# A change to a kernel

A Trainium2 kernel in raw Bass. Each change is traced through the code before it is run; then its result is given, and at the end why.

## The inputs

From the reference program:

~~~python
kernel_name = 'mk_seq_postln_d1_jaxref_r8_5413f3'
~~~

The reference program's inputs, by name, type and shape:

~~~text
L0_attn_x: float32 [4, 1024, 256]
L0_attn_Wq: float32 [256, 2048]
L0_attn_bq: float32 [2048]
L0_attn_Wk: float32 [256, 2048]
L0_attn_bk: float32 [2048]
L0_attn_Wv: float32 [256, 2048]
L0_attn_bv: float32 [2048]
L0_attn_Wo: float32 [2048, 256]
L0_attn_bo: float32 [256]
L0_ffn_w_gate: int8 [256, 1024]
L0_ffn_w_up: int8 [256, 1024]
L0_ffn_w_down: int8 [1024, 256]
L0_ffn_s_gate: float32 [1024]
L0_ffn_s_up: float32 [1024]
L0_ffn_s_down: float32 [256]
~~~

## The kernel

This version passes the check below. Parts that the changes do not touch are left out, as marked.

~~~python
import numpy as np
import concourse.bass as bass
from concourse import mybir
F32, F32R, BF16, I8 = mybir.dt.float32, mybir.dt.float32r, mybir.dt.bfloat16, mybir.dt.int8
ACT, ALU, AX = mybir.ActivationFunctionType, mybir.AluOpType, mybir.AxisListType
B, N, DIM = 4, 1024, 256
H, D = 16, 128
P = 128
KT = DIM // P
NT = N // P
GQ = 512
TPG = GQ // P
HEADS = B * H
PAIRS = HEADS // 2
INTER = 1024
JT = INTER // P
FG = B * N // GQ
SCALE = D ** -0.5
EPS = 1e-5
MASKED = -1e38
WQKV = 3 * KT * P
def layer(nc, x_rows, x_cols, w_heads, bias_qk, bias_v, wo_heads, bias_o, wg8, wu8, wd8, s_gate, s_up,
          s_down, rope_cos, rope_sin, ident_in, mask_in, out):
    def sb(name, shape, dt=F32):
        return nc.alloc_sbuf_tensor(name, shape, dt)
    def pb(name, cols):
        return nc.alloc_psum_tensor(name, [P, cols], F32)
    def sem(name):
        return nc.alloc_semaphore(name)
    recip_d = nc.dram_tensor("recip_d", (2, GQ), F32).ap()
    attn_d = nc.dram_tensor("attn_d", (B, P, NT, DIM), F32).ap()
    xT = sb("xT", [P, 2, KT, N], F32R)
    x_raw = sb("x_raw", [P, KT, N])
# ... lines 34 to 36 left out
    W = [sb(f"W{s}", [P, 2, 2, KT, P], F32R) for s in "AB"]
    WV = sb("WV", [P, 2, KT, 2, P], F32R)
    WO = sb("WO", [P, 2, 2, DIM], F32R)
    QK = [sb(f"QK{s}", [P, 2, 2, N], F32R) for s in "AB"]
    V = [sb(f"V{s}", [P, 2, NT, 2 * P], F32R) for s in "AB"]
    OT = [sb(f"OT{s}", [P, 2, N], F32R) for s in "AB"]
    prob_at = [[P * sum(TPG * g + z + 1 for z in range(i)) for i in range(TPG + 1)] for g in range(2)]
    prob = [sb(f"prob{g}", [P, prob_at[g][TPG]]) for g in range(2)]
    PT = sb("PT", [P, 2, 2, GQ], F32R)
    resid = sb("resid", [P, 2 * NT, DIM])
    cos_t = sb("cos_t", [P, N])
    sin_t = sb("sin_t", [P, N])
    proj = sb("proj", [P, 2, GQ])
    swap = sb("swap", [P, 2, GQ])
    rot = sb("rot", [P, 4, GQ])
    norm_o = sb("norm_o", [P, 2, GQ])
    recip_b = sb("recip_b", [P, 2, GQ])
    ident = sb("ident", [P, P])
    mask_row = sb("mask_row", [P, N], BF16)
    zeros = sb("zeros", [P, GQ], BF16)
    bqk = sb("bqk", [P, 2, H])
    bias_m = sb("bias_m", [P, 2, 2])
    bias_o_m = sb("bias_o_m", [P, 2])
    bv_t = sb("bv_t", [P, H])
    neg_max = sb("neg_max", [P, NT])
    row_sum = sb("row_sum", [P, NT])
    recip = sb("recip", [P, 2, TPG])
    w8, w32 = (x_raw[:, :, :].rearrange("p t n -> p (t n)")[:, 0:3 * KT * INTER // 4].bitcast(t)
               .rearrange("p (w n) -> p w n", w=3) for t in (I8, mybir.dt.int32))
    sg_t = sb("sg_t", [P, 2, JT])
    bo_b = sb("bo_b", [P, DIM])
    sd_b = sb("sd_b", [P, DIM])
    stats = sb("stats", [P, 2, TPG, 6])
    mv = sb("mv", [P, 2, TPG, 2])
    var_eps = sb("var_eps", [P, 2, TPG])
    rstd = sb("rstd", [P, 2, TPG])
    minus_half = sb("minus_half", [P, TPG])
    S = [pb("S0", N), pb("S1", N)]
    TP = [pb("TP0", GQ), pb("TP1", GQ)]
    O = pb("O", GQ)
    PJ = pb("PJ", GQ)
    v_psum = PJ[:, :].rearrange("p (t c) -> p t c", t=2)
    consts_in, resid_in, consts_ready = (sem(n) for n in ("consts_in", "resid_in", "consts_ready"))
    W_in, x_first, x_in = sem("W_in"), sem("x_first"), sem("x_in")
    WV_in, wv_hi, wv_lo = sem("WV_in"), sem("wv_hi"), sem("wv_lo")
    attn_out, attn_in, late_in = sem("attn_out"), sem("attn_in"), sem("late_in")
    WO_in = sem("WO_in")
    w_hi, w_lo, WO_hi, WO_lo = (sem(n) for n in ("w_hi", "w_lo", "WO_hi", "WO_lo"))
    x_hi, x_lo = sem("x_hi"), sem("x_lo")
    scored, transposed, attended, chunked, v_made, wo_made = (
        sem(n) for n in ("scored", "transposed", "attended", "chunked", "v_made", "wo_made"))
    exped, pt_hi, chunk_sb, rot_hi, v_hi, o_hi = (
        sem(n) for n in ("exped", "pt_hi", "chunk_sb", "rot_hi", "v_hi", "o_hi"))
    maxed, pt_lo, cos_done, rot_done, v_lo, o_norm, recip_ok, added = (
        sem(n) for n in ("maxed", "pt_lo", "cos_done", "rot_done", "v_lo", "o_norm", "recip_ok", "added"))
    bias_at, bias_o_at, o_biased = sem("bias_at"), sem("bias_o_at"), sem("o_biased")
    sin_done, rot_lo, o_lo = (sem(n) for n in ("sin_done", "rot_lo", "o_lo"))
    swapped = [sem("swapped0"), sem("swapped1")]
    recip_out = sem("recip_out")
    recip_in = [sem("recip_in0"), sem("recip_in1")]
    def n_scored(n, s):
        return 8 * n + (s + 1)
    def score_view(a, s):
        if s == TPG:
            return a.rearrange("p (b c) -> p b c", b=2)[:, :, 0:(s + 1) * P // 2]
        return a[:, 0:(s + 1) * P]
    def row_view(a, s):
        return a.rearrange("p (b c) -> p b c", b=2) if s == TPG else a
    def n_step(n, k):
        return 12 * n + (k + 1 - 8)
    def n_four(m, c):
        return 4 * m + (c + 1)
    def n_w(m, q):
        return 2 * m + (q + 1)
    def n_pair(n, par):
        return n + 2 if par == 0 else n + 1
    def n_v(n, par, i):
        return 2 * n_pair(n, par) + (i + 1)
    def n_v_all(head, par):
        return 2 * head + (4 if par == 0 else 2)
    def makes_v(n):
        return not (isinstance(n, int) and n >= HEADS - 2)
    def v_group(n, par, s):
        if isinstance(n, int) and n < 0:
            return s - 4 if s >= 4 else None
        return {5: 2 * par, 7: 2 * par + 1}.get(s) if makes_v(n) else None
    def n_x(b, half):
        return b * 2 + (half + 1)
    def qk_part(w):
        return w[:, 0:2 * KT * P].rearrange("p (q t c) -> p q t c", q=2, t=KT)
    def v_part(w):
        return w[:, :, 2 * KT * P:].rearrange("h p (t c) -> p h t c", t=KT)
    def by_head(part):
        return WV[:, part, :, :, :].rearrange("p t h c -> p h t c")
    def half_resid(b):
        return resid[:, bass.ds((b & 1) * NT, NT), :]
    def halves(a, part, half):
        return (a if part is None else a[:, part])[:, :, half * GQ:(half + 1) * GQ]
    def n_group(n, g):
        return 2 * n + (g + 1)
    def n_made(n, i):
        return 2 * (n - 2) + (i + 1)
    def n_added(n, i):
        return 2 * (n - 2) + (4 + i + 1)
    def wait(e, s, value):
        if not (isinstance(value, int) and value <= 0):
            e.wait_ge(s, value)
    def n_has(n, project):
        return project and not (isinstance(n, int) and n + 2 >= HEADS)
    def w_piece(n, s):
        return s - (4 if isinstance(n, int) and n < 0 else 2)
    def output_of(n, par, s, out_proj):
        if not out_proj:
            return None
        if par == 0:
            slots = {2: 0, 3: 1, 6: 2, 7: 3} if isinstance(n, int) and n == HEADS else {2: 0, 3: 1}
        else:
            slots = {1: 2, 2: 3}
        return (n - par, slots[s]) if s in slots else None
    def output_bank(s):
        return S[(s + 1) % 2][:, GQ:]
    def step(k):
        g, j = (1, k) if k < 8 else (0, k - 8)
        return g, j, max(0, j - TPG * g) * P
    def sequence_timelines(e, run):
        def four(first, next_x=None):
            run(first, 0, 0, True, True, True, True)
            run(first + 1, 1, 0, True, True, True, True)
            run(first + 2, 0, 1, True, True, True, True, next_x)
            run(first + 3, 1, 1, True, True, True, True, next_x)
        run(-1, 1, 1, False, False, True, False)
        run(0, 0, 0, True, False, True, False)
        run(1, 1, 0, True, True, True, False)
        run(2, 0, 1, True, True, True, True)
        run(3, 1, 1, True, True, True, True)
        with e.Fori(1, H // 4 - 1) as it:
            four(it * 4)
        with e.Fori(0, B - 1) as b:
            four(b * H + (H - 4), b + 1)
            with e.Fori(1, H // 4) as it:
                four(b * H + it * 4 + (H - 4))
        run(HEADS - 4, 0, 0, True, True, True, True)
        run(HEADS - 3, 1, 0, True, True, True, True)
        run(HEADS - 2, 0, 1, True, True, True, True)
        run(HEADS - 1, 1, 1, True, True, False, True)
        run(HEADS, 0, 0, False, True, False, True)
    free_v = [V[0][:, a, :, :].rearrange("p t d -> p (t d)") for a in range(2)]
    ffn_w = [xT[:, a, :, :].rearrange("p t n -> p (t n)") for a in range(2)] + [free_v[0]]
    x1T = [t.rearrange("p (a t q) -> p a t q", a=2, t=KT)
           for t in (free_v[1], OT[0][:, :, :].rearrange("p a n -> p (a n)"))]
    fuse = [q[:, :, :, :].rearrange("p a b n -> p (a b n)").rearrange("p (a j q) -> p a j q", a=2, q=GQ)
            for q in QK]
    fuse_f, silu = proj, swap
    down_s = norm_o[:, :, :].rearrange("p b (t c) -> p b t c", c=DIM)
    down_psum = [x[:, :].rearrange("p (t c) -> p t c", c=DIM) for x in (O, PJ)]
    x1 = rot[:, :, 0:DIM]
    w8_in, w_ready, half_in, x1_in = (sem(n) for n in ("w8_in", "w_ready", "half_in", "x1_in"))
    summed, measured, averaged, eps_in, powed = (
        [sem(f"{n}{w}") for w in (1, 2)] for n in ("summed", "measured", "averaged", "eps_in", "powed"))
    x1_done, y_done, out_done = (sem(n) for n in ("x1_done", "y_done", "out_done"))
    normalised = (x1_done, y_done)
    xt_up, xt_hi, xt_lo, gate_up, silued, fused, fuse_hi, fuse_lo, downed, down_read = (
        sem(n) for n in ("xt_up", "xt_hi", "xt_lo", "gate_up", "silued", "fused", "fuse_hi", "fuse_lo", "downed",
                         "down_read"))
    DOWN_AFTER = {0: [-2], 1: [-1], 2: [], 3: [0, 1], 4: [2], 5: [3], 6: [4], 7: [5]}
    late_rows = [p[:, 0:tiles * DIM].rearrange("p (t c) -> p t c", c=DIM) for p, tiles in ((prob[1], 12), (prob[0], 4))]
    def rows(g, t, count=1):
        if g < 2:
            held = resid[:, g * TPG + t:g * TPG + t + count, :]
        elif g < 5:
            held = late_rows[0][:, (g - 2) * TPG + t:(g - 2) * TPG + t + count, :]
        elif g == 5:
            held = late_rows[1][:, t:t + count, :]
        else:
            held = resid[:, (g - 4) * TPG + t:(g - 4) * TPG + t + count, :]
        return held.rearrange("p a c -> p (a c)")
    def groups(run):
        for g in range(FG):
            run(g, g % 2, g == 0, g < FG - 1)
    with nc.Block() as block:
        @block.sync
        def _(sp):
            for half, loaded in ((0, x_first), (1, x_in)):
                sp.dma_start(halves(x_raw, None, half), x_cols[0][:, :, half * GQ:(half + 1) * GQ].rearrange(
                    "t p n -> p t n")).then_inc(loaded, 16)
            for dst, src in ((bqk[:, :, :], bias_qk), (cos_t[:, :], rope_cos), (sin_t[:, :], rope_sin),
# ... lines 223 to 225 left out
                             (sd_b[:, :], s_down.to_broadcast([P, DIM]))):
                sp.dma_start(dst, src).then_inc(consts_in, 16)
            def run(n, par, vb, own, prev, project, out_proj, next_x=None):
                for s in range(8):
                    if project and s < 4:
                        m, c = n + 1, s
                        sp.wait_ge(chunk_sb, n_four(m, c))
                        for lo, hi in ((0, D // 2), (D // 2, 0)):
                            sp.dma_start(swap[lo:lo + D // 2, c % 2, :],
                                         proj[hi:hi + D // 2, c % 2, :]).then_inc(swapped[c % 2], 16)
                    if isinstance(n, int) and n == 0 and s == 6:
                        for b in range(2):
                            sp.dma_start(resid[:, b * NT:(b + 1) * NT, :], x_rows[b]).then_inc(resid_in, 16)
                    if isinstance(n, int) and n == HEADS - 2 and s == 0:
                        sp.wait_ge(x_lo, n_x(B - 1, 1))
                        for i, src in enumerate((wg8, wu8, wd8)):
                            sp.dma_start(w32[:, i, :], src).then_inc(w8_in, 16)
                    if prev and s in (1, 2):
                        reciprocals(n - 1, 1, s == 1)
                    if own and s in (4, 5):
                        reciprocals(n, 0, s == 4)
                    if s == 0 and par == 0 and next_x is not None:
                        sp.wait_ge(x_lo, n_x(next_x - 1, 1))
                        sp.dma_start(x_raw[:, :, :], x_cols[bass.ds(next_x, 1)].rearrange("b t p n -> p (b t) n")
                                     ).then_inc(x_in, 16)
            def reciprocals(n, g, out_part):
                if out_part:
                    sp.wait_ge(recip_ok, n_group(n, g))
                    sp.dma_start(recip_d[g].rearrange("(p t) -> p t", p=P), recip[:, g, :]
                                 ).then_inc(recip_out, 16)
                else:
                    sp.wait_ge(recip_out, 16 * n_group(n, g))
                    sp.dma_start(recip_b[:, g, :], recip_d[g:g + 1, :].to_broadcast([P, GQ])
                                 ).then_inc(recip_in[g], 16)
            sequence_timelines(sp, run)
            sp.wait_ge(transposed, n_step(HEADS, 7))
            sp.dma_start(late_rows[0][:, 0:NT, :], attn_d[1]).then_inc(late_in, 16)
            sp.dma_start(late_rows[0][:, NT:NT + TPG, :], attn_d[2][:, 0:TPG, :]).then_inc(late_in, 16)
            sp.dma_start(late_rows[1], attn_d[2][:, TPG:NT, :]).then_inc(late_in, 16)
            out_v = out.rearrange("(g t p) c -> g p t c", t=TPG, p=P)
            for g in range(FG):
                sp.wait_ge(y_done, 4 * g + 4)
                sp.dma_start(out_v[g], rows(g, 0, TPG).rearrange("p (t c) -> p t c", c=DIM)).then_inc(out_done, 16)
            sp.wait_ge(out_done, 16 * FG)
        @block.gpsimd
        def _(pool):
            def run(n, par, vb, own, prev, project, out_proj, next_x=None):
                m = n + 1
                for s in range(8):
                    if isinstance(n, int) and n == HEADS - 1 and s == 2:
                        inverse_root(0, 0)
                    if prev and par == 0 and s == 0:
                        pool.wait_ge(WO_hi, n >> 1)
                        nc.gpsimd.tensor_tensor(WO[:, :, 1, :], wo_raw[:, :, :], WO[:, :, 0, :].bitcast(F32),
                                                ALU.subtract).then_inc(WO_lo, 1)
                    if prev and s in (1, 7):
                        g = s // 4
                        q, o = (1 - par) , slice(g * GQ, (g + 1) * GQ)
                        pool.wait_ge(o_hi, n_group(n - 1, g))
                        nc.gpsimd.tensor_tensor(norm_o[:, g, :], norm_o[:, g, :],
                                                bias_o_m[:, q:q + 1].to_broadcast([P, GQ]),
                                                ALU.add).then_inc(o_biased, 1)
                        pool.wait_ge(o_biased, n_group(n - 1, g))
                        nc.gpsimd.tensor_tensor(OT[q][:, 1, o], norm_o[:, g, :], OT[q][:, 0, o].bitcast(F32),
                                                ALU.subtract).then_inc(o_lo, 1)
                    if project and 1 <= s < 5:
                        c = s - 1
                        pool.wait_ge(swapped[c % 2], 32 * (2 * m + (c // 2 + 1)))
                        half = slice((c // 2) * GQ, (c // 2 + 1) * GQ)
                        nc.gpsimd.tensor_tensor(swap[:, c % 2, :], swap[:, c % 2, :], sin_t[:, half],
                                                ALU.mult).then_inc(sin_done, 1)
                        pool.wait_ge(sin_done, n_four(m, c))
                        pool.wait_ge(cos_done, n_four(m, c))
                        nc.gpsimd.tensor_tensor(rot[:, c, :], rot[:, c, :], swap[:, c % 2, :],
                                                ALU.add).then_inc(rot_done, 1)
                    if next_x is not None and par == 0 and s in (2, 5):
                        half = s // 4
                        pool.wait_ge(x_hi, n_x(next_x, half))
                        nc.gpsimd.tensor_tensor(halves(xT, 1, half), halves(x_raw, None, half),
                                                halves(xT, 0, half).bitcast(F32), ALU.subtract).then_inc(x_lo, 1)
                    if project and 3 <= s < 7:
                        c = s - 3
                        pool.wait_ge(rot_hi, n_four(m, c))
                        half = slice((c // 2) * GQ, (c // 2 + 1) * GQ)
                        q = QK[1 - par]
                        nc.gpsimd.tensor_tensor(q[:, c % 2, 1, half], rot[:, c, :],
                                                q[:, c % 2, 0, half].bitcast(F32),
                                                ALU.subtract).then_inc(rot_lo, 1)
                    if n_has(n, project) and w_piece(n, s) in range(2):
                        w_low(n + 2, par, w_piece(n, s))
                    if par == 0 and s == 1 and own and makes_v(n):
                        pool.wait_ge(wv_hi, (n >> 1) + 2)
                        nc.gpsimd.tensor_tensor(by_head(1), wv_raw[:, :, :, :], by_head(0).bitcast(F32),
                                                ALU.subtract).then_inc(wv_lo, 1)
            def w_low(m, buf, q):
                pool.wait_ge(w_hi, n_w(m, q))
                nc.gpsimd.tensor_tensor(W[buf][:, q, 1, :, :], w_raw[:, q, :, :],
                                        W[buf][:, q, 0, :, :].bitcast(F32), ALU.subtract).then_inc(w_lo, 1)
# ... lines 324 to 329 left out
            def inverse_root(w, g):
                pool.wait_ge(eps_in[w], g + 1)
                wait(pool, normalised[w], TPG * g)
                nc.gpsimd.tensor_tensor(rstd[:, w, :], var_eps[:, w, :], minus_half[:, :], ALU.pow
                                        ).then_inc(powed[w], 1)
            sequence_timelines(pool, run)
            def group(g, par, first, more):
                for j in range(JT):
                    pool.wait_ge(fuse_hi, 8 * g + (j + 1))
                    nc.gpsimd.tensor_tensor(fuse[j % 2][:, 1, j // 2, :], fuse_f[:, j % 2, :],
                                            fuse[j % 2][:, 0, j // 2, :].bitcast(F32),
                                            ALU.subtract).then_inc(fuse_lo, 1)
                    if more and j == 1:
                        inverse_root(0, g + 1)
                    if not first and j == 4:
                        inverse_root(1, g - 1)
            groups(group)
            inverse_root(1, FG - 1)
        @block.scalar
        def _(act):
            copy = lambda o, i: nc.scalar.activation(o, i, ACT.Copy)
            act.dma_start(w_raw[:, :, :, :], qk_part(w_heads[0])).then_inc(W_in, 16)
            act.dma_start(wv_raw[:, :, :, :], v_part(w_heads[0:2])).then_inc(WV_in, 16)
            def x_high(b, half):
                if isinstance(b, int) and half == 0:
                    act.wait_ge(x_first, 16)
                else:
                    act.wait_ge(x_in, b * 16 + 16)
                copy(halves(xT, 0, half), halves(x_raw, None, half)).then_inc(x_hi, 1)
            def w_high(m, buf, q):
                act.wait_ge(W_in, 16 * (m + 1))
                copy(W[buf][:, q, 0, :, :].rearrange("p t c -> p (t c)"),
                     w_raw[:, q, :, :].rearrange("p t c -> p (t c)")).then_inc(w_hi, 1)
            def head_column(m):
                return slice(m % H, m % H + 1) if isinstance(m, int) else bass.ds(m & (H - 1), 1)
            def projection_bias(m, buf):
                nc.scalar.copy(bias_m[:, buf, :], bqk[:, :, head_column(m)].rearrange("p b h -> p (b h)")
                               ).then_inc(bias_at, 1)
            def load_w(m):
                act.wait_ge(w_lo, n_w(m - 1, 1))
                src = w_heads[m % H] if isinstance(m, int) else \
                    w_heads[bass.ds(m & (H - 1), 1), :, :].rearrange("b p n -> (b p) n")
                act.dma_start(w_raw[:, :, :, :], qk_part(src)).then_inc(W_in, 16)
            def wv_high(pair):
                act.wait_ge(WV_in, 16 * (pair + 1))
                wait(act, v_made, 4 * pair)
                copy(by_head(0), wv_raw[:, :, :, :]).then_inc(wv_hi, 1)
            def load_wv(n):
                act.wait_ge(wv_lo, (n >> 1) + 2)
                src = w_heads[(n + 4) % H:(n + 4) % H + 2] if isinstance(n, int) else \
                    w_heads.rearrange("(a h) p n -> a h p n", h=2)[bass.ds(((n >> 1) + 2) & (H // 2 - 1), 1)
                                                                   ].rearrange("a h p n -> (a h) p n")
                act.dma_start(wv_raw[:, :, :, :], v_part(src)).then_inc(WV_in, 16)
# ... lines 383 to 388 left out
            load_wv(-2)
            act.wait_ge(consts_ready, 1)
            projection_bias(0, 0)
            def run(n, par, vb, own, prev, project, out_proj, next_x=None):
                m, nxt = n + 1, 1 - par
                for s in range(8):
                    if s < 4:
                        if own:
                            softmax(n, s)
                        if project:
                            chunk_out(m, nxt, s)
                        if isinstance(n, int) and n == HEADS - 1:
                            ffn_weights(s)
                        if prev:
# ... lines 403 to 412 left out
                    if i is not None:
# ... lines 414 to 416 left out
                        copy(V[1 - vb][:, 0, 2 * i:2 * i + 2, :], v_psum).then_inc(v_hi, 1)
                    if isinstance(n, int) and n == HEADS and s == 4:
                        for t in range(TPG):
                            fixed_x1(0, t)
                    if prev and s in (0, 4):
                        g = s // 4
                        o = slice(g * GQ, (g + 1) * GQ)
                        act.wait_ge(o_norm, n_group(n - 1, g))
                        act.wait_ge(bias_o_at, n)
                        if not isinstance(n, int) or n > 2:
                            act.wait_ge(added, n_added(n, -1) if par == 0 else n_added(n - 1, 2 * g + 1))
                        nc.scalar.activation(OT[nxt][:, 0, o], norm_o[:, g, :], ACT.Identity,
                                             bias=bias_o_m[:, nxt:nxt + 1]).then_inc(o_hi, 1)
                    if isinstance(n, int) and n == HEADS and s == 5:
                        for t in range(KT):
                            x1T_high(0, 0, t)
                    if project and 3 <= s < 7:
                        c = s - 3
                        half = slice((c // 2) * GQ, (c // 2 + 1) * GQ)
                        act.wait_ge(rot_done, n_four(m, c))
                        copy(QK[nxt][:, c % 2, 0, half], rot[:, c, :]).then_inc(rot_hi, 1)
                    if n_has(n, project) and w_piece(n, s) in range(2):
                        w_high(n + 2, par, w_piece(n, s))
                    if par == 0 and s == 1 and own and makes_v(n):
                        wv_high((n >> 1) + 1)
                    if par == 0 and s == 5 and own and makes_v(n) and n_has(n + 2 if isinstance(n, int) else n, True):
                        load_wv(n)
                    if s == 5 and n_has(n, project):
                        projection_bias(n + 2, par)
                    if s == 5 and own:
                        wait(act, o_lo, n_group(n - 2, 1))
                        nc.scalar.copy(bias_o_m[:, par:par + 1], bv_t[:, head_column(n)]).then_inc(bias_o_at, 1)
                    if w_piece(n, s) == 3 and n_has(n + 1 if isinstance(n, int) else n, project):
                        load_w(n + 3)
                    if next_x is not None and par == 0 and s == 0:
# ... lines 452 to 454 left out
                    if next_x is not None and par == 1 and s == 3:
                        act.wait_ge(attn_out, next_x * 16)
                        act.dma_start(half_resid(next_x), x_rows[bass.ds(next_x, 1)].rearrange("b p t c -> (b p) t c")
                                      ).then_inc(resid_in, 16)
                    if isinstance(n, int) and n == HEADS - 2 and s == 0:
                        act.wait_ge(added, n_added(HEADS - H, 3))
                        act.dma_start(attn_d[B - 2], resid[:, 0:NT, :]).then_inc(attn_out, 16)
                    if isinstance(n, int) and n == HEADS - 2 and s == 6:
                        act.wait_ge(attn_out, 16 * B)
                        act.dma_start(resid[:, 0:NT, :], attn_d[0]).then_inc(attn_in, 16)
                    if s == 3 and par == 1 and own:
                        wait(act, WO_lo, (n - 1) >> 1)
                        pair = (n - 1) >> 1
                        src = wo_heads[pair % (H // 2)] if isinstance(n, int) else \
                            wo_heads[bass.ds(pair & (H // 2 - 1), 1), :, :].rearrange("b p n -> (b p) n")
                        act.dma_start(wo_raw[:, :, :], src.rearrange("p (h c) -> p h c", h=2)).then_inc(WO_in, 16)
                    if s == 7 and par == 1 and own:
                        wait(act, wo_made, 2 * (n - 1))
                        act.wait_ge(WO_in, 8 * (n + 1))
                        copy(WO[:, :, 0, :], wo_raw[:, :, :]).then_inc(WO_hi, 1)
            def probs_hi(n, k):
                g, j, c0 = step(k)
                act.wait_ge(transposed, n_step(n, k))
                wait(act, attended, n_step(n, k) - 2)
                copy(PT[:, k % 2, 0, c0:], TP[k % 2][:, c0:]).then_inc(pt_hi, 1)
            def softmax(n, s):
                g, i, cols = s // TPG, s % TPG, (s + 1) * P
                act.wait_ge(maxed, n_scored(n, s))
                wait(act, recip_ok, n_group(n - 1, g))
                row = prob[g][:, prob_at[g][i]:prob_at[g][i] + cols]
                nc.scalar.activation(row, row, ACT.Exp, bias=neg_max[:, s:s + 1], scale=-1.0,
                                     accum_out=row_sum[:, s:s + 1]).then_inc(exped, 1)
            def chunk_out(m, m_par, c):
                act.wait_ge(chunked, n_four(m, c))
                act.wait_ge(bias_at, m + 1)
                wait(act, rot_done, n_four(m, c) - 2)
                nc.scalar.activation(proj[:, c % 2, :], S[c % 2][:, GQ:], ACT.Identity,
                                     bias=bias_m[:, m_par, c % 2:c % 2 + 1],
                                     scale=SCALE if c % 2 == 0 else 1.0).then_inc(chunk_sb, 1)
            def ffn_weights(piece):
                i, cols = piece // 2, slice((piece % 2) * INTER, (piece % 2 + 1) * INTER)
                act.wait_ge(w8_in, 48)
                act.wait_ge(chunked, n_four(HEADS - 1, 3))
                copy(ffn_w[i][:, cols], w8[:, i, cols]).then_inc(w_ready, 1)
            def fixed_x1(g, t):
                act.wait_ge(x1_done, TPG * g + (t + 1))
                wait(act, xt_up, 2 * g)
                copy(x1[:, t, :], rows(g, t)).then_inc(x1_in, 1)
            def x1T_high(g, par, t):
                act.wait_ge(xt_up, KT * g + (t + 1))
                copy(x1T[par][:, 0, t, :], TP[t][:, :]).then_inc(xt_hi, 1)
            sequence_timelines(act, run)
# ... lines 507 to 518 left out
                    if more and j == 6:
                        for t in range(KT):
                            x1T_high(g + 1, 1 - par, t)
            groups(group)
        @block.vector
        def _(dve):
            sub = lambda o, a, b: nc.vector.tensor_tensor(o, a, b, ALU.subtract)
            dve.wait_ge(w_hi, 1)
            sub(W[0][:, 0, 1, :, :], w_raw[:, 0, :, :], W[0][:, 0, 0, :, :].bitcast(F32)).then_inc(w_lo, 1)
            for half in range(2):
                dve.wait_ge(x_hi, half + 1)
                sub(halves(xT, 1, half), halves(x_raw, None, half), halves(xT, 0, half).bitcast(F32)
                    ).then_inc(x_lo, 1)
                if half == 0:
                    dve.wait_ge(w_hi, 2)
                    sub(W[0][:, 1, 1, :, :], w_raw[:, 1, :, :], W[0][:, 1, 0, :, :].bitcast(F32)).then_inc(w_lo, 1)
                    dve.wait_ge(wv_hi, 1)
                    sub(by_head(1), wv_raw[:, :, :, :], by_head(0).bitcast(F32)).then_inc(wv_lo, 1)
            dve.wait_ge(consts_in, 16 * 10)
            nc.vector.tensor_scalar(bqk[:, 0, :], bqk[:, 0, :], SCALE, None, ALU.mult).then_inc(consts_ready, 1)
            nc.vector.memset(mask_row[:, 0:N - P], 0.0).then_inc(consts_ready, 1)
            nc.vector.tensor_copy(mask_row[:, N - P:], rot[:, 0, 0:P]).then_inc(consts_ready, 1)
            nc.vector.memset(zeros[:, :], 0.0).then_inc(consts_ready, 1)
            dve.wait_ge(consts_ready, 4)
            def run(n, par, vb, own, prev, project, out_proj, next_x=None):
                m, nxt = n + 1, 1 - par
                for s in range(8):
                    if isinstance(n, int) and n == 1 and s == 7:
                        dve.wait_ge(resid_in, 16 * 2)
                        nc.vector.memset(stats[:, 0, 0, :], 0.0).then_inc(added, 4)
                    if isinstance(n, int) and n == HEADS - 1:
                        if s == 0:
                            dve.wait_ge(attn_in, 16)
                            first_sums(0)
                        if s == 1:
                            moments(0, 0)
                        if s == 3:
                            normalise(0, 0)
                        if s == 5:
                            ffn_down_weights()
                    if isinstance(n, int) and n == HEADS and s == 5:
                        x1T_low(0, 0)
                    if own:
                        dve.wait_ge(scored, n_scored(n, s))
                        masked_scores(n, s)
                    if prev and s in (0, 4):
                        g = s // 4
                        dve.wait_ge(attended, n_step(n - 1, 11) if g == 0 else n_step(n, 7))
                        dve.wait_ge(recip_in[g], 16 * n)
                        wait(dve, o_lo, n_group(n - 1, g) - 2)
                        by_tile = lambda x: x.rearrange("d (t p) -> d t p", p=P)
                        nc.vector.tensor_tensor(by_tile(norm_o[:, g, :]), by_tile(O[:, :]),
                                                recip_b[:, g, :].rearrange("d (p t) -> d t p", p=P),
                                                ALU.mult).then_inc(o_norm, 1)
                    if s >= 4 and own:
                        probs_lo(n, s + 4)
                    i = v_group(n, par, s)
                    if i is not None:
                        dve.wait_ge(v_hi, n_v(n, par, i))
                        tiles = slice(2 * i, 2 * i + 2)
                        sub(V[1 - vb][:, 1, tiles, :], v_psum, V[1 - vb][:, 0, tiles, :].bitcast(F32)).then_inc(v_lo, 1)
                    done = output_of(n, par, s, out_proj)
                    if done:
                        add_output(s, *done)
                    if s < 4 and prev:
                        probs_lo(n, 2 * s)
                    if s < 3 and project:
                        rotate_cos(s, m)
                    if s < 4 and prev:
                        probs_lo(n, 2 * s + 1)
                    if s == 3 and project:
                        rotate_cos(s, m)
                    if own and s == 4:
                        reciprocal(n, 0)
                    if prev and s == 0:
                        reciprocal(n - 1, 1)
            def masked_scores(n, s):
                g, i, cols = s // TPG, s % TPG, (s + 1) * P
                wait(dve, transposed, n_step(n, 7) if g else n_step(n - 1, 11))
                wait(dve, exped, n_scored(n - 1, s))
                dve.nop(nofuse=True)
                nc.vector.tensor_tensor_reduce(row_view(prob[g][:, prob_at[g][i]:prob_at[g][i] + cols], s),
                                               score_view(S[s % 2], s), row_view(mask_row[:, N - cols:], s),
                                               -1.0, -MASKED, ALU.add, ALU.min,
                                               neg_max[:, s:s + 1]).then_inc(maxed, 1)
            def probs_lo(n, k):
                g, j, c0 = step(k)
                dve.wait_ge(pt_hi, n_step(n, k))
                sub(PT[:, k % 2, 1, c0:], TP[k % 2][:, c0:],
                    PT[:, k % 2, 0, c0:].bitcast(F32)).then_inc(pt_lo, 1)
            def add_output(s, n, i):
                dve.wait_ge(wo_made, n_made(n, i))
                dve.wait_ge(added, n_added(n, -1))
                if isinstance(n, int):
                    at = ((n - 2) // H % 2) * NT + 2 * i
                    into = resid[:, at:at + 2, :]
                else:
                    into = resid[:, bass.ds((((n - 2) >> 4) & 1) * NT + 2 * i, 2), :]
                if i == 0:
                    dve.wait_ge(resid_in, (((n - 2) >> 4) + 2) * 16)
                into = into.rearrange("p a c -> p (a c)")
                nc.vector.tensor_tensor(into, into, output_bank(s), ALU.add).then_inc(added, 1)
            def rotate_cos(c, m):
                half = slice((c // 2) * GQ, (c // 2 + 1) * GQ)
                dve.wait_ge(chunk_sb, n_four(m, c))
                wait(dve, rot_lo, n_four(m - 1, c))
                nc.vector.tensor_tensor(rot[:, c, :], proj[:, c % 2, :], cos_t[:, half],
                                        ALU.mult).then_inc(cos_done, 1)
            def reciprocal(n, g):
                dve.wait_ge(exped, n_scored(n, 4 * g + 3))
                wait(dve, recip_out, 16 * (n_group(n, g) - 2))
                nc.vector.reciprocal(recip[:, g, :], row_sum[:, 4 * g:4 * g + 4]).then_inc(recip_ok, 1)
            def ffn_down_weights():
                dve.wait_ge(w8_in, 48)
                dve.wait_ge(attended, n_step(HEADS - 1, 7))
                nc.vector.tensor_copy(ffn_w[2], w8[:, 2, :]).then_inc(w_ready, 1)
            def by_two(x):
                return x.unsqueeze(1).to_broadcast([P, 2, DIM])
            def moments(w, g):
                for t in range(TPG):
                    dve.wait_ge(summed[w], 2 * g + (t // 2 + 1))
                    wait(dve, averaged[w], TPG * g)
                    dve.nop(nofuse=True)
                    nc.vector.bn_stats(stats[:, w, t, :], rows(g, t)).then_inc(measured[w], 1)
                for t in range(TPG):
                    dve.wait_ge(measured[w], TPG * g + (t + 1))
                    wait(dve, normalised[w], TPG * g)
                    dve.nop(nofuse=True)
                    nc.vector.bn_aggr(mv[:, w, t, :], stats[:, w, t, :]).then_inc(averaged[w], 1)
                dve.wait_ge(averaged[w], TPG * g + TPG)
                wait(dve, powed[w], g)
                nc.vector.tensor_scalar(var_eps[:, w, :], mv[:, w, :, 1], EPS, None, ALU.add).then_inc(eps_in[w], 1)
            def normalise(w, g):
                dve.wait_ge(powed[w], g + 1)
                for t in range(TPG):
                    nc.vector.tensor_scalar(rows(g, t), rows(g, t), mv[:, w, t, 0:1], rstd[:, w, t:t + 1],
                                            ALU.subtract, ALU.mult).then_inc(normalised[w], 1)
            def first_sums(g):
                if g == 2:
                    dve.wait_ge(late_in, 48)
                if g == FG - 2:
                    dve.wait_ge(added, n_added(HEADS, 3))
                for pair in range(2):
                    two = rows(g, 2 * pair, 2)
                    nc.vector.tensor_tensor(two.rearrange("p (a c) -> p a c", a=2), two.rearrange(
                        "p (a c) -> p a c", a=2), by_two(bo_b[:, :]), ALU.add).then_inc(summed[0], 1)
            def down_scaled(g):
                for pair in range(2):
                    dve.wait_ge(downed, 8 * g + JT)
                    dve.wait_ge(summed[1], 2 * g)
                    nc.vector.tensor_tensor(down_s[:, pair, :, :], down_psum[pair], by_two(sd_b[:, :]),
                                            ALU.mult).then_inc(down_read, 1)
            def second_sums(g):
                for pair in range(2):
                    two = rows(g, 2 * pair, 2)
                    dve.wait_ge(down_read, 2 * g + (pair + 1))
                    dve.wait_ge(x1_done, TPG * g + TPG)
                    nc.vector.tensor_tensor(two, two, down_s[:, pair, :, :].rearrange("p t c -> p (t c)"),
                                            ALU.add).then_inc(summed[1], 1)
            def x1T_low(g, par):
                for t in range(KT):
                    dve.wait_ge(xt_hi, KT * g + (t + 1))
                    sub(x1T[par][:, 1, t, :], TP[t][:, :], x1T[par][:, 0, t, :].bitcast(F32)).then_inc(xt_lo, 1)
            sequence_timelines(dve, run)
            def group(g, par, first, more):
                for j in range(JT):
# ... lines 685 to 688 left out
                    wait(dve, fuse_lo, 8 * g + (j - 1))
                    nc.vector.scalar_tensor_tensor(fuse_f[:, j % 2, :], S[j % 2][:, GQ:], sg_t[:, 1, j:j + 1],
                                                   silu[:, j % 2, :], ALU.mult, ALU.mult).then_inc(fused, 1)
                    if more and j == 0:
# ... lines 693 to 711 left out
        def _(pe):
            mm = nc.tensor.matmul
            def run(n, par, vb, own, prev, project, out_proj, next_x=None):
# ... lines 715 to 731 left out
                def transposes(k):
                    g, j, c0 = step(k)
                    pe.wait_ge(exped, n_scored(n, 3) if g == 0 else n_scored(n - 1, 7))
                    wait(pe, pt_lo, n_step(n, k) - 2)
                    for i in range(c0 // P, TPG):
                        last = nc.tensor.transpose(TP[k % 2][:, i * P:(i + 1) * P],
                                                   prob[g][:, prob_at[g][i] + j * P:prob_at[g][i] + (j + 1) * P],
                                                   ident[:, :])
                    last.then_inc(transposed, 1)
                def attend(nn, k, who, buf):
                    g, j, c0 = step(k)
                    if j == 0:
                        head = nn - 1 if g else nn
                        pe.wait_ge(v_lo, n_v_all(head, who))
                        wait(pe, o_norm, n_group(head, g) - 1)
                    pe.wait_ge(pt_lo, n_step(nn, k))
                    v = V[buf][:, :, :, who * P:(who + 1) * P]
# ... lines 749 to 753 left out
                def chunk(c):
                    half = slice((c // 2) * GQ, (c // 2 + 1) * GQ)
                    if c < 2:
                        pe.wait_ge(w_lo, n_w(m, c))
# ... lines 758 to 763 left out
                    for i, (pw, px) in enumerate(((0, 0), (0, 1), (1, 0))):
                        for t in range(KT):
                            last = mm(S[c % 2][:, GQ:], W[nxt][:, c % 2, pw, t, :], xT[:, px, t, half],
                                      start=i == 0 and t == 0, stop=i == 2 and t == KT - 1)
                    last.then_inc(chunked, 1)
# ... lines 769 to 781 left out
                def output_read(s):
                    before = output_of(n, par, s - 1, out_proj)
                    if before:
                        pe.wait_ge(added, n_added(*before))
                def output(s, nn, i):
                    if i == 0:
                        pe.wait_ge(WO_lo, nn >> 1)
                    pe.wait_ge(o_lo, n_group(nn - 1, i // 2))
                    if project:
                        pe.wait_ge(chunk_sb, n_four(m, s - 1))
# ... lines 792 to 799 left out
                for s in range(8):
# ... lines 801 to 812 left out
                    elif prev and s < 4:
# ... lines 814 to 816 left out
                        transposes(2 * s + 1)
                    if isinstance(n, int) and n == HEADS and s == 5:
                        x1_transposes(0)
                    i = v_group(n, par, s)
# ... lines 821 to 831 left out
            def x1_transposes(g):
                pe.wait_ge(x1_in, g * TPG + TPG)
                wait(pe, xt_lo, 2 * g)
                for t in range(KT):
                    for i in range(TPG):
                        last = nc.tensor.transpose(TP[t][:, i * P:(i + 1) * P], x1[:, i, t * P:(t + 1) * P],
                                                   ident[:, :])
                    last.then_inc(xt_up, 1)
# ... lines 840 to 842 left out
            def down(g, j):
                pe.wait_ge(fuse_lo, 8 * g + (j + 1))
                if j == 0:
                    wait(pe, down_read, 2 * g)
                    for bank in (O, PJ):
                        mm(bank[:, :], zeros[:, 0:P], zeros[:, :], start=True, stop=False)
                for i in range(TPG):
                    for part in range(2):
                        last = mm(down_psum[i // 2][:, i % 2, :], fuse[j % 2][:, part, j // 2, i * P:(i + 1) * P],
                                  ffn_w[2].rearrange("p (j c) -> p j c", j=JT)[:, j, :],
                                  start=False, stop=j == JT - 1 and part == 1 and i % 2 == 1)
                last.then_inc(downed, 1)
# ... lines 855 to 877 left out
def rope_tables():
    inv = (1.0 / 10000.0 ** (np.arange(0, D, 2, dtype=np.float32) / np.float32(D))).astype(np.float32)
    f = (np.arange(N, dtype=np.float32)[:, None] * inv[None, :]).astype(np.float32)
    f = np.concatenate([f, f], axis=1).T.astype(np.float64)
    sign = np.where(np.arange(D) < D // 2, -1.0, 1.0)[:, None]
    return np.cos(f).astype(np.float32), (sign * np.sin(f)).astype(np.float32)
def kernel(**inputs):
    import concourse.bacc as _bacc
    from concourse.bass_utils import run_bass_kernel_spmd as _run
    a = {k.split("_", 1)[1]: np.asarray(v) for k, v in inputs.items()}
    x = a["attn_x"]
    cos, sin = rope_tables()
    def heads(w):
        return w.reshape(KT, P, H, P).transpose(2, 1, 0, 3)
    def words(w):
        return np.ascontiguousarray(w.transpose(1, 0, 2)).reshape(P, -1).view(np.int32)
# ... lines 894 to 915 left out
    for name, v in arrays.items():
        v = np.ascontiguousarray(v)
        feed[f"in_{name}"] = v
        args[name] = nc.dram_tensor(f"in_{name}", v.shape, mybir.dt.from_np(v.dtype), kind="ExternalInput").ap()
    args["out"] = nc.dram_tensor("out", (B * N, DIM), F32, kind="ExternalOutput").ap()
# ... lines 921 to 924 left out
~~~

## The check

Each version is built for the chip and then run in the instruction-level simulator with its race detector on. The run must end, and the outputs must be finite and agree with the reference within bounds. A version can fail by a data race, a semaphore race, a deadlock, NaN or inf, wrong values, a read of memory that it has not written, or a refusal by the build. The simulator fills memory that was never written with NaN and refuses most reads of bytes that still belong to an earlier tile. The race detector takes semaphore waits and drains, with what follows from them, as order. Queue order serves between TensorE's matmuls and transposes, except in the row-tile case below; on another engine it does not order a compute instruction's write after an earlier compute instruction's read, whatever the distance. It also counts as data races, when nothing orders them, two engines on one PSUM bank and 32-partition quadrant, reads included; two matmuls from different row tiles of one tiling mode into one bank and quadrant; and two Pool instructions in which different Q7 cores both read or both write the same 16 partitions, the cores being counted from each operand's start partition. A wait on an engine's compute instruction covers its earlier compute instructions. Most reads of SBUF or PSUM bytes last written under another tensor's name are refused, padding included.

## Change 1, to the kernel above

~~~diff
--- before.py
+++ after.py
@@ -60,7 +60,8 @@
     bv_t = sb("bv_t", [P, H])
     neg_max = sb("neg_max", [P, NT])
     row_sum = sb("row_sum", [P, NT])
-    recip = sb("recip", [P, 2, TPG])
+    recip = sb("recip", [P, 2, 32])
+    recip_t = sb("recip_t", [P, 2, 32])
     w8, w32 = (x_raw[:, :, :].rearrange("p t n -> p (t n)")[:, 0:3 * KT * INTER // 4].bitcast(t)
                .rearrange("p (w n) -> p w n", w=3) for t in (I8, mybir.dt.int32))
     sg_t = sb("sg_t", [P, 2, JT])
@@ -92,7 +93,7 @@
     bias_at, bias_o_at, o_biased = sem("bias_at"), sem("bias_o_at"), sem("o_biased")
     sin_done, rot_lo, o_lo = (sem(n) for n in ("sin_done", "rot_lo", "o_lo"))
     swapped = [sem("swapped0"), sem("swapped1")]
-    recip_out = sem("recip_out")
+    recip_out, recip_at = sem("recip_out"), sem("recip_at")
     recip_in = [sem("recip_in0"), sem("recip_in1")]
     def n_scored(n, s):
         return 8 * n + (s + 1)
@@ -169,11 +170,11 @@
         run(1, 1, 0, True, True, True, False)
         run(2, 0, 1, True, True, True, True)
         run(3, 1, 1, True, True, True, True)
-        with e.Fori(1, H // 4 - 1) as it:
+        for it in range(1, H // 4 - 1):
             four(it * 4)
-        with e.Fori(0, B - 1) as b:
+        for b in range(0, B - 1):
             four(b * H + (H - 4), b + 1)
-            with e.Fori(1, H // 4) as it:
+            for it in range(1, H // 4):
                 four(b * H + it * 4 + (H - 4))
         run(HEADS - 4, 0, 0, True, True, True, True)
         run(HEADS - 3, 1, 0, True, True, True, True)
@@ -251,10 +252,11 @@
             def reciprocals(n, g, out_part):
                 if out_part:
                     sp.wait_ge(recip_ok, n_group(n, g))
-                    sp.dma_start(recip_d[g].rearrange("(p t) -> p t", p=P), recip[:, g, :]
-                                 ).then_inc(recip_out, 16)
+                    for k in range(P // 32):
+                        sp.dma_start(recip_d[g].rearrange("(t k p) -> k t p", t=TPG, p=32)[k],
+                                     recip_t[32 * k:32 * k + TPG, g, :]).then_inc(recip_out, 16)
                 else:
-                    sp.wait_ge(recip_out, 16 * n_group(n, g))
+                    sp.wait_ge(recip_out, 64 * n_group(n, g))
                     sp.dma_start(recip_b[:, g, :], recip_d[g:g + 1, :].to_broadcast([P, GQ])
                                  ).then_inc(recip_in[g], 16)
             sequence_timelines(sp, run)
@@ -351,7 +353,7 @@
             act.dma_start(w_raw[:, :, :, :], qk_part(w_heads[0])).then_inc(W_in, 16)
             act.dma_start(wv_raw[:, :, :, :], v_part(w_heads[0:2])).then_inc(WV_in, 16)
             def x_high(b, half):
-                if isinstance(b, int) and half == 0:
+                if isinstance(b, int) and b == 0 and half == 0:
                     act.wait_ge(x_first, 16)
                 else:
                     act.wait_ge(x_in, b * 16 + 16)
@@ -480,7 +482,7 @@
             def softmax(n, s):
                 g, i, cols = s // TPG, s % TPG, (s + 1) * P
                 act.wait_ge(maxed, n_scored(n, s))
-                wait(act, recip_ok, n_group(n - 1, g))
+                wait(act, recip_at, n_group(n - 1, g))
                 row = prob[g][:, prob_at[g][i]:prob_at[g][i] + cols]
                 nc.scalar.activation(row, row, ACT.Exp, bias=neg_max[:, s:s + 1], scale=-1.0,
                                      accum_out=row_sum[:, s:s + 1]).then_inc(exped, 1)
@@ -539,7 +541,8 @@
             nc.vector.memset(mask_row[:, 0:N - P], 0.0).then_inc(consts_ready, 1)
             nc.vector.tensor_copy(mask_row[:, N - P:], rot[:, 0, 0:P]).then_inc(consts_ready, 1)
             nc.vector.memset(zeros[:, :], 0.0).then_inc(consts_ready, 1)
-            dve.wait_ge(consts_ready, 4)
+            nc.vector.memset(recip[:, :, :], 0.0).then_inc(consts_ready, 1)
+            dve.wait_ge(consts_ready, 5)
             def run(n, par, vb, own, prev, project, out_proj, next_x=None):
                 m, nxt = n + 1, 1 - par
                 for s in range(8):
@@ -566,9 +569,7 @@
                         dve.wait_ge(attended, n_step(n - 1, 11) if g == 0 else n_step(n, 7))
                         dve.wait_ge(recip_in[g], 16 * n)
                         wait(dve, o_lo, n_group(n - 1, g) - 2)
-                        by_tile = lambda x: x.rearrange("d (t p) -> d t p", p=P)
-                        nc.vector.tensor_tensor(by_tile(norm_o[:, g, :]), by_tile(O[:, :]),
-                                                recip_b[:, g, :].rearrange("d (p t) -> d t p", p=P),
+                        nc.vector.tensor_tensor(norm_o[:, g, :], O[:, :], recip_b[:, g, :],
                                                 ALU.mult).then_inc(o_norm, 1)
                     if s >= 4 and own:
                         probs_lo(n, s + 4)
@@ -626,8 +627,11 @@
                                         ALU.mult).then_inc(cos_done, 1)
             def reciprocal(n, g):
                 dve.wait_ge(exped, n_scored(n, 4 * g + 3))
-                wait(dve, recip_out, 16 * (n_group(n, g) - 2))
-                nc.vector.reciprocal(recip[:, g, :], row_sum[:, 4 * g:4 * g + 4]).then_inc(recip_ok, 1)
+                wait(dve, recip_ok, n_group(n, g) - 2)
+                nc.vector.reciprocal(recip[:, g, 0:TPG], row_sum[:, 4 * g:4 * g + 4]).then_inc(recip_at, 1)
+                dve.wait_ge(recip_at, n_group(n, g))
+                wait(dve, recip_out, 64 * (n_group(n, g) - 2))
+                nc.vector.transpose(recip_t[:, g, :], recip[:, g, :]).then_inc(recip_ok, 1)
             def ffn_down_weights():
                 dve.wait_ge(w8_in, 48)
                 dve.wait_ge(attended, n_step(HEADS - 1, 7))
~~~

### Trace

1. The hunks, in order.
- `recip` grows from [P, 2, 4] to [P, 2, 32]; new `recip_t` [P, 2, 32].
- New semaphore `recip_at`.
- Three `e.Fori` loops become Python `range` loops, so `n`, `b` and `next_x` become ints on every engine.
- SP `reciprocals`: one DMA becomes four, from `recip_t[32*k:32*k+TPG, g, :]`; the `recip_out` wait becomes `64 * n_group`.
- `x_high`: the test gains `b == 0`.
- `softmax` waits on `recip_at` instead of `recip_ok`.
- A memset of `recip`, with the DVE wait going from 4 to 5.
- The `norm_o` multiply loses its rearranged views.
- `reciprocal` becomes reciprocal, then transpose.

2. Space. Main tensors in bytes per partition: xT 16384, x_raw 8192, W 8192, WV 4096, WO 4096, QK 32768, V 32768, OT 16384, prob (1280+3328)·4 = 18432, PT 8192, resid 16384, cos and sin 8192, proj, swap, norm_o and recip_b 16384, rot 8192. That is 198656. ident, mask_row and zeros add 3584, bo_b and sd_b 2048, and the small ones 712, giving 205000. Lines 34 to 36 are left out. The uses of w_raw, wv_raw and wo_raw show 2·2·128·4 = 2048 each, so about 211144. The change adds 224 + 256 = 480, giving 211624. The Trainium skill's SBUF page puts usable space at about 208 KiB, which is 212992. About 1.3 KiB remains, more than a few 32-byte roundings of small tensors can use. It fits, subject to the hidden lines.

3. Unrolled range. The first loop gives `four(4)` and `four(8)`: n 4..11. b = 0 gives 12, then 16, 20, 24; b = 1 gives 28, then 32, 36, 40; b = 2 gives 44, then 48, 52, 56, ending at n = 59. Then HEADS-4 = 60. No head is skipped or repeated, and all engines share the function.

4. Do the `isinstance(n, int)` branches now act differently in the middle? `n == 0`, `n == 1`, `HEADS-2`, `HEADS-1` and `HEADS` never match 4..59. `n_has` needs n + 2 < 64: at 59, 61, true. `makes_v` needs n < 62: true. `load_w` tests n_has(n+1): at 59, 62 < 64, true, loading head 62 % 16 = 14. `load_wv` at n = 58 tests 60 + 2 < 64, true, and slices 14:16; at n = 12 it slices 0:2, as the register mask does. `add_output` uses `((n - 2) // H % 2) * NT + 2 * i`: n = 18 gives 8, equal to the shift form, so the branches agree. `n > 2` keeps the `added` wait.

5. `x_high` with int b. For next_x = 1, half 0, the old test would have taken `x_first`, which is long satisfied, and read x_raw while the reload is in flight. The new `b == 0` sends it to `act.wait_ge(x_in, b * 16 + 16)` = 32, which is the initial second half's 16 plus the reload's 16. Next_x = 3 waits 64, after three reloads. That hazard is shut off by the diff. `bass.ds(next_x, 1)` and `half_resid(next_x)` with ints name the same constant slices; lines 452 to 454 are unseen.

6. Values through the transpose. `recip[q, g, t]` belongs to query t·128 + q of group g. The Trainium skill's VectorE page says the DVE transposes independent 32×32 blocks, so recip_t[32k + t, g, p] = recip[32k + p, g, t]. The DMA sends partition 32k + t, column p, to `"(t k p) -> k t p"` at [k][t][p], which is t·128 + 32k + p. With k = 3, t = 2, p = 5: 256 + 96 + 5 = 357, the query 101 of tile 2. `recip_b` is then in tile-major order, matching the O columns, and the plain multiply is right. Source and destination are both [4, 32], with partitions on dim 0.

7. Unwritten bytes? The transpose reads all 32 columns while the reciprocal writes 4. Columns 4..31 come from `nc.vector.memset(recip[:, :, :], 0.0)`, held by `dve.wait_ge(consts_ready, 5)`. The transpose writes every byte of recip_t[:, g, :] before any DMA. Earlier consumers of consts_ready at lower counts still see the same first four DVE increments; the fifth comes later on the same engine. Both names have a writer.

8. DVE order inside `reciprocal`. Is the same-engine read after write covered? The VectorE page warns that a following DVE op may read stale data without a semaphore; `dve.wait_ge(recip_at, n_group(n, g))` stands between them. Counts: (0,0) makes 1, (0,1) makes 2, (63,1) makes 128, in DVE order. Rewriting recip[g] for G needs transpose G-2 to have finished reading: `wait(dve, recip_ok, n_group(n, g) - 2)`. First trips G = 1, 2 skip at zero or below, with nothing earlier but the memset.

9. recip_t reuse and the four DMAs. Can the shared `recip_out` be met early? SP issues out(G), then in(G) waits 64·G, then out(G+1) follows on the same queue. So increments of G+1 cannot begin until all 64 of G have arrived. The DMA page warns that partial counts from two DMAs sharing a semaphore mislead; here only the full count of the four is waited on. The DVE wait `64 * (n_group(n, g) - 2)` before the transpose thus covers the DMA reads of recip_t two groups back. The last value is 64·128 = 8192; the Trainium skill does not say what a semaphore's maximum is.

10. recip_d and recip_b. Does out(n, 0) overwrite recip_d[0] before in(n-1, 0) read it? DVE waits `recip_in[g], 16 * n` at s = 0 of run n, then issues transpose (n, 0) at s = 4, which gives the recip_ok that SP waits for. For g = 1 the wait is at s = 4 of run n and the transpose of (n, 1) at s = 0 of run n+1. The multiply's read of recip_b lies before the same transpose, and a wait on an engine's compute instruction covers its earlier compute instructions. Both overwrites are ordered.

11. ACT's moved wait. `softmax` overwrites row_sum[:, s], which the reciprocal reads. recip_at is posted by exactly that reciprocal, and n_group(n-1, g) is its count. At n = 5, s = 0 the value is 9, posted by reciprocal(4, 0). recip_ok had no other duty for ACT here. That closes the read.

12. Deadlock? Reciprocal(n, 0) at s = 4 needs recip_out 64·(2n-1), issued by SP at s = 4 of run n-1. Reciprocal(n-1, 1) at s = 0 needs out(n-2, 1), issued at s = 1 of run n-1. SP's out waits only on recip_ok from DVE. No cycle is formed.

13. Legality. The transpose has SBUF operands, fp32, both starting at partition 0, dims multiples of 32. The multiply has one PSUM input, O, and one SBUF input; both are contiguous with 512 columns.

14. Weighing. No fault found. The riskiest new access is the transpose rewriting recip_t while four DMAs may still read it; `wait(dve, recip_out, 64 * (n_group(n, g) - 2))` closes it. What remains uncertain is the unseen lines under int arguments and the narrow space margin. The forecast is that the version should pass.

Verdict before the run: it passes the check (chance of passing: 85 in 100).

### Result

The version passed the check. It also gave the right result on a Trainium2 chip.

## Why change 1 passed

A near version failed with a data race:

~~~text
RaceCondition: Single-core race (core 0)
READ(x_raw) without proper synchronization with prior op WRITE(x_raw) that updates x_in to 32, but this READ only waited on x_in >= 16. The prior op is SDMA packets on HWDGE queue of SP (qSPDynamicHW) engines 0,1,2,3,4,5,6,7,8,9,10,11,12,13,14,15 (#271 on engine 0).
Prior Instruction I-439 :  SP DMACopy wait:S[x_lo]>=2 out=[dt.float32@x_raw_set:[[2048, 128], [1024, 2], [1, 1024]]] in=[dt.float32@in_x_cols_set+262144:[[1024, 128], [131072, 2], [1, 1024]]] queue=qSPDynamicHW mode=Copy oob_is_err=True cce_op=AluOpType.bypass single_packet=False ant_dge_precooked=True  update:S[x_in]+=16
[cut]
~~~

From that version to this one:

~~~diff
--- before.py
+++ after.py
@@ -354,5 +354,5 @@
             act.dma_start(wv_raw[:, :, :, :], v_part(w_heads[0:2])).then_inc(WV_in, 16)
             def x_high(b, half):
-                if isinstance(b, int) and half == 0:
+                if isinstance(b, int) and b == 0 and half == 0:
                     act.wait_ge(x_first, 16)
                 else:
~~~

The weakest place is the guard in `x_high`, not the new transpose. Once the `Fori` loops become `range` loops, `b` is an int for every batch. The old test `isinstance(b, int) and half == 0` had meant "batch 0", because later batches carried a register; unrolled, it also catches `next_x` 1 to 3.

`x_first` is raised once, by the first-half load, so for batch 1 half 0 that wait is already met. ACT would then copy `x_raw` while SP's reload of it is in flight. The near version's message shows this: the prior write raises `x_in` to 32 (16 from the initial second half, 16 from the reload, I-439), while the read "only waited on x_in >= 16". The 16 likely came from batch 0 half 1.

With `b == 0` added, batch 1 takes `act.wait_ge(x_in, b * 16 + 16)`, which is 32. The rule comes from the message: where a read is ordered by the load's own semaphore, as ACT's is here, it must wait for the value that the write's increment reaches. The Trainium skill's DMA page likewise makes the full completion count the sign that data has landed. In the kernel before the change, the register type of `b` sent later batches to that wait.

The trace in hindsight. The forecast was right. Step 5 decided it: it computed 32 for batch 1 and named the hazard that the near version then showed. Its 64 for `next_x` 3 also agrees with the code. The pass settles the doubt about the space margin in step 2 and, for the simulator, the one about the top count 8192 in step 9; the chip run gave the right result with both. Step 2 inferred the sizes of lines 34 to 36 from use, and step 5 left lines 452 to 454 unseen.

To carry over. When a register loop is unrolled into a Python `range`, recheck every `isinstance(..., int)` test that stood for "first trip", and recompute which semaphore and value each later trip then waits on.
